# Expert phase schedule: one more expert pair issued inside the pipeline, a slot for each expert's product, router stages and expert sums spread differently

A Trainium2 kernel in raw Bass, reviewed for correctness before it was run.

## The reference

~~~python
import numpy as np
import jax
import jax.numpy as jnp
def _softmax(x, axis=-1):
    return jax.nn.softmax(x, axis=axis)
def _gelu(x):
    return jax.nn.gelu(x, approximate=True)
def _silu(x):
    return jax.nn.silu(x)
def _sigmoid(x):
    return jax.nn.sigmoid(x)
def _layernorm(x, axis=-1, eps=1e-05):
    m = jnp.mean(x, axis=axis, keepdims=True)
    v = jnp.var(x, axis=axis, keepdims=True)
    return (x - m) / jnp.sqrt(v + eps)
def _scatter_add(tgt, idx, src, axis=0):
    return tgt.at[idx].add(src)
def _segment_sum(src, seg, n):
    return jax.ops.segment_sum(src, seg, n)
kernel_name = 'mk_flamingo_gated_d1_seqx_r8_2be15c'
def setup_inputs(seed: int=0):
    np.random.seed(seed)
    _w = jnp.asarray
    def _rec_inputs():
        import jax
        import jax.numpy as jnp
        _rk = jax.random.key(seed)
        x = -0.0002928 + 1 * jax.random.normal(jax.random.fold_in(_rk, 1), (8, 128, 128), jnp.float32)
        _lenS = 128 - jax.random.randint(jax.random.fold_in(_rk, 7), (8,), 0, max(1, 128 // 4) + 1, jnp.int32)
        _lenS2 = 128 - jax.random.randint(jax.random.fold_in(_rk, 8), (8,), 0, max(1, 128 // 4) + 1, jnp.int32)
        _ctx_1024P = jax.random.normal(jax.random.fold_in(_rk, 11), (8, 16, 128), jnp.float32)
        _ctx_1024c = jax.random.dirichlet(jax.random.fold_in(_rk, 511), 0.3 * jnp.ones((16,), jnp.float32), (8, 128))
        _ctx_1024t = jnp.einsum('bsk,bkd->bsd', _ctx_1024c, _ctx_1024P)
        _ctx_1024t = _ctx_1024t * jax.lax.rsqrt(jnp.mean(jnp.square(_ctx_1024t)) + 1e-12) * 0.953939
        ctx_1024 = -1.39393e-06 + 0.999914 * (_ctx_1024t + 0.3 * jax.random.normal(jax.random.fold_in(_rk, 611), (8, 128, 128), jnp.float32))
        _g = jax.random.normal(jax.random.fold_in(_rk, 9001), (2, 1), jnp.float32)
        _g = jnp.sign(_g) * jnp.maximum(jnp.abs(_g), 1.0) + (_g == 0) * 1.0
        g_xattn = _g[0]
        g_ffn = _g[1]
        return (x, ctx_1024, g_xattn, g_ffn)
    x, ctx_1024, g_xattn, g_ffn = _rec_inputs()
    def _L0_xattn_setup():
        import jax, jax.numpy as jnp
        import numpy as np
        MODEL_DIM = 128
        NUM_HEADS = 16
        HEAD_DIM = MODEL_DIM // NUM_HEADS
        SCALE = HEAD_DIM ** (-0.5)
        key = jax.random.key(seed)
        ks = jax.random.split(key, 8)
        B, LQ, LC = (2, 256, 256)
        std = MODEL_DIM ** (-0.5)
        return {'query': jax.random.normal(ks[0], (B, LQ, MODEL_DIM), jnp.float32), 'context': jax.random.normal(ks[1], (B, LC, MODEL_DIM), jnp.float32), 'Wq': jax.random.normal(ks[2], (MODEL_DIM, MODEL_DIM), jnp.float32) * std, 'bq': jnp.zeros((MODEL_DIM,), jnp.float32), 'Wkv': jax.random.normal(ks[3], (MODEL_DIM, 2 * MODEL_DIM), jnp.float32) * std, 'bkv': jnp.zeros((2 * MODEL_DIM,), jnp.float32), 'Wout': jax.random.normal(ks[4], (MODEL_DIM, MODEL_DIM), jnp.float32) * std, 'bout': jnp.zeros((MODEL_DIM,), jnp.float32)}
    _L0_xattn_all = _L0_xattn_setup()
    _L0_xattn_in = {k: v for k, v in _L0_xattn_all.items() if k in ('Wq', 'bq', 'Wkv', 'bkv', 'Wout', 'bout')}
    del _L0_xattn_all
    def _L0_ffn_setup():
        import jax, jax.numpy as jnp
        import numpy as np
        TOP_K = 2
        EPS = 1e-09
        key = jax.random.key(seed)
        ks = jax.random.split(key, 6)
        B, T, D, H, E = (4, 256, 128, 256, 8)
        x = jax.random.normal(ks[0], (B, T, D), dtype=jnp.float32)
        Wg = jax.random.normal(ks[1], (E, D), dtype=jnp.float32) * 0.02
        W1 = jax.random.normal(ks[2], (E, 2 * H, D), dtype=jnp.float32) * 0.02
        b1 = jax.random.normal(ks[3], (E, 2 * H), dtype=jnp.float32) * 0.02
        Wo = jax.random.normal(ks[4], (D, H), dtype=jnp.float32) * 0.02
        bo = jax.random.normal(ks[5], (D,), dtype=jnp.float32) * 0.02
        return {'x': x, 'Wg': Wg, 'W1': W1, 'b1': b1, 'Wo': Wo, 'bo': bo}
    _L0_ffn_all = _L0_ffn_setup()
    _L0_ffn_in = {k: v for k, v in _L0_ffn_all.items() if k in ('Wg', 'W1', 'b1', 'Wo', 'bo')}
    del _L0_ffn_all
    return {'x': x, 'ctx_1024': ctx_1024, 'g_xattn': g_xattn, 'g_ffn': g_ffn, 'L0_xattn_Wq': _L0_xattn_in['Wq'], 'L0_xattn_bq': _L0_xattn_in['bq'], 'L0_xattn_Wkv': _L0_xattn_in['Wkv'], 'L0_xattn_bkv': _L0_xattn_in['bkv'], 'L0_xattn_Wout': _L0_xattn_in['Wout'], 'L0_xattn_bout': _L0_xattn_in['bout'], 'L0_ffn_Wg': _L0_ffn_in['Wg'], 'L0_ffn_W1': _L0_ffn_in['W1'], 'L0_ffn_b1': _L0_ffn_in['b1'], 'L0_ffn_Wo': _L0_ffn_in['Wo'], 'L0_ffn_bo': _L0_ffn_in['bo']}
def reference(x, ctx_1024, g_xattn, g_ffn, L0_xattn_Wq, L0_xattn_bq, L0_xattn_Wkv, L0_xattn_bkv, L0_xattn_Wout, L0_xattn_bout, L0_ffn_Wg, L0_ffn_W1, L0_ffn_b1, L0_ffn_Wo, L0_ffn_bo):
    import jax
    import jax.numpy as jnp
    def _L0_xattn_ref(query, context, Wq, bq, Wkv, bkv, Wout, bout):
        import jax, jax.numpy as jnp
        import numpy as np
        MODEL_DIM = 128
        NUM_HEADS = 16
        HEAD_DIM = MODEL_DIM // NUM_HEADS
        SCALE = HEAD_DIM ** (-0.5)
        B, LQ, _ = query.shape
        LC = context.shape[1]
        H, D = (NUM_HEADS, HEAD_DIM)
        q = query @ Wq + bq
        kv = context @ Wkv + bkv
        kv = kv.reshape(B, LC, H, D, 2)
        k = jnp.transpose(kv[..., 0], (0, 2, 1, 3))
        v = jnp.transpose(kv[..., 1], (0, 2, 1, 3))
        q = jnp.transpose(q.reshape(B, LQ, H, D), (0, 2, 1, 3))
        scores = jnp.einsum('bhid,bhjd->bhij', q, k) * SCALE
        attn = jax.nn.softmax(scores, axis=-1)
        out = jnp.einsum('bhij,bhjd->bhid', attn, v)
        out = jnp.transpose(out, (0, 2, 1, 3)).reshape(B, LQ, H * D)
        return out @ Wout + bout
    def _L0_ffn_ref(x, Wg, W1, b1, Wo, bo):
        import jax, jax.numpy as jnp
        import numpy as np
        TOP_K = 2
        EPS = 1e-09
        E = Wg.shape[0]
        gate_logits = jnp.einsum('btd,ed->bte', x, Wg)
        gate_scores = jax.nn.softmax(gate_logits, axis=-1)
        topk_val, topk_idx = jax.lax.top_k(gate_scores, TOP_K)
        topk_val = topk_val / (topk_val.sum(axis=-1, keepdims=True) + EPS)
        comb = (jax.nn.one_hot(topk_idx, E, dtype=x.dtype) * topk_val[..., None]).sum(axis=-2)
        out = jnp.zeros_like(x)
        for e in range(E):
            h = jnp.einsum('btd,hd->bth', x, W1[e]) + b1[e]
            a, b = jnp.split(h, 2, axis=-1)
            g = a * jax.nn.sigmoid(b)
            eo = jnp.einsum('bth,dh->btd', g, Wo) + bo
            out = out + eo * comb[..., e:e + 1]
        return out
    x = x + jnp.tanh(g_xattn[0]) * _L0_xattn_ref(_layernorm(x, axis=-1), ctx_1024, L0_xattn_Wq, L0_xattn_bq, L0_xattn_Wkv, L0_xattn_bkv, L0_xattn_Wout, L0_xattn_bout)
    x = x + jnp.tanh(g_ffn[0]) * _L0_ffn_ref(_layernorm(x, axis=-1), L0_ffn_Wg, L0_ffn_W1, L0_ffn_b1, L0_ffn_Wo, L0_ffn_bo)
    return x
_drawn_inputs = setup_inputs
def setup_inputs(seed=0):
    import zlib
    import numpy as np
    out = dict(_drawn_inputs(seed))
    spreads = {'L0_xattn_bq': (0.0, 0.456), 'L0_xattn_bkv': (0.0, 0.1), 'L0_xattn_bout': (0.0, 0.1)}
    factors = {'L0_ffn_Wg': 2.881, 'L0_ffn_b1': 26.724, 'L0_ffn_bo': 2.779}
    for name, (base, spread) in spreads.items():
        noise = np.random.default_rng([zlib.crc32(name.encode()), seed]).standard_normal(out[name].shape)
        drawn = base * np.exp(spread * noise) if base else spread * noise
        out[name] = jnp.asarray(drawn.astype(out[name].dtype))
    for name, factor in factors.items():
        out[name] = (out[name] * factor).astype(out[name].dtype)
    return out
~~~

## The kernel before

This version passed the check below.

Parts that the change does not touch are left out, as marked.

~~~python
import concourse.bass as bass
from concourse import mybir
from contextlib import ExitStack
def flamingo_gated_block(nc, x, ctx_in, g_xattn, g_ffn, Wq, bq, Wkv, bkv, Wout, bout, Wg, W1, b1, Wo, bo, out):
    fp32, fp32r, u32 = mybir.dt.float32, mybir.dt.float32r, mybir.dt.uint32
    ALU, ACT, AX = mybir.AluOpType, mybir.ActivationFunctionType, mybir.AxisListType
    T, P, D = x.shape
    NH = 16
    HD = D // NH
    NG = 4
    HG = NH // NG
    GP = P // NG
    SCALE = float(HD) ** -0.5
    NE, H2, _ = W1.shape
    NC = H2 // P
    HH = H2 // 2
    PH = HH // NC
    LN_EPS, TOP_EPS = 1e-5, 1e-9
    T0 = 2
    RB = 4
    PAIRS = NE // 2
    GL = 6
    es = ExitStack()
    with es:
        def sb(name, shape, dt=fp32):
            return es.enter_context(nc.sbuf_tensor(name, shape, dt))
        def sem(name):
            return es.enter_context(nc.semaphore(name))
        xs = sb("xs", [P, T, D])
        cs = sb("cs", [P, T, D])
        wq = sb("wq", [D, D])
        wkv = sb("wkv", [D, 2 * D])
        wout = sb("wout", [D, D])
        wo = sb("wo", [D, HH])
        wg = sb("wg", [NE, D])
        w1 = sb("w1", [P, NE, NC * D])
        b1s = sb("b1s", [P, NE, NC])
        bqk = sb("bqk", [D, 3])
        bvb = sb("bvb", [P, 2 * D])
        boutb = sb("boutb", [P, D])
        bob = sb("bob", [P, D])
        gates = sb("gates", [P, 2])
        ident = sb("ident", [P, P])
        head_mask = sb("head_mask", [P, HG])
        row_mask = sb("row_mask", [P, HG])
        ones_r = sb("ones_r", [P, NG, P], fp32r)
        group_mask = sb("group_mask", [P, NG])
        idle = sb("idle", [P, 512], mybir.dt.bfloat16)
        half_pow = sb("half_pow", [P, T])
        iota8 = sb("iota8", [P, NE])
        tanh_g = sb("tanh_g", [P, 2])
        wqk = sb("wqk", [D, 2, D])
        wv = sb("wv", [D, D])
        wout_t = sb("wout_t", [D, D])
        wo_t = sb("wo_t", [D, HH])
        woT = sb("woT", [P, 2, D])
        wgT = sb("wgT", [D, NE])
        bob_t = sb("bob_t", [P, D])
        stats = sb("stats", [P, T, 6])
        mv = sb("mv", [P, T, 2])
        var_eps = sb("var_eps", [P, T])
        rstd = sb("rstd", [P, T])
        xn = sb("xn", [P, 3, D])
        xcT = sb("xcT", [D, 2, 2 * P])
        qk = sb("qk", [D, 2, 2, P])
        qk_hi = sb("qk_hi", [D, 3, 2, P], fp32r)
# ... lines 67 to 103 left out
        wsum = sb("wsum", [P, NE, NC])
        w_copy = sb("w_copy", [P, D])
        w1b = sb("w1b", [P, NE, NC])
        w_hi = sb("w_hi", [D, NE, H2], fp32r)
        w_lo = sb("w_lo", [D, NE, H2], fp32r)
        sig = sb("sig", [P, 3, 2, HH])
        gl = sb("gl", [P, GL, HH])
        gacc = sb("gacc", [P, 2, HH])
        gsum = sb("gsum", [P, 2, HH])
        gb = sb("gb", [P, HH])
        bo_share = sb("bo_share", [P, RB, D])
        gT = sb("gT", [P, 2, 2, P])
        y = sb("y", [P, 2, D])
        ps = es.enter_context(nc.psum_tensor("ps", [P, 8, 512], fp32))
        MXB, SCB, PVB, AB, WB, OB = 0, 2, 4, 5, 6, 7
        d_x = [sem(f"d_x{n}") for n in range(2)]
        d_c = [sem(f"d_c{n}") for n in range(2)]
        d_w1 = [sem(f"d_w1_{n}") for n in range(4)]
        d_out = [sem(f"d_out{n}") for n in range(2)]
        d_g, d_wq, d_wkv, d_bqk, d_bv, d_bout, d_wout, d_wo, d_wg, d_bo, d_b1 = [
            sem(n) for n in ("d_g", "d_wq", "d_wkv", "d_bqk", "d_bv", "d_bout", "d_wout", "d_wo", "d_wg", "d_bo",
                             "d_b1")]
        (s_setup, s_AT, s_AP, s_MX, s_mT, s_SC, s_PV, s_OT, s_aT, s_OP, s_XT, s_RT, s_WT, s_FF, s_GT, s_WO) = [
            sem(n) for n in ("s_setup", "s_AT", "s_AP", "s_MX", "s_mT", "s_SC", "s_PV", "s_OT", "s_aT", "s_OP",
                             "s_XT", "s_RT", "s_WT", "s_FF", "s_GT", "s_WO")]
        (a_tanh, a_setup, a_xc, a_hi, a_exp, a_o, a_aT, a_xT, a_lg, a_re, a_wh, a_sum, a_sig, a_gT) = [
            sem(n) for n in ("a_tanh", "a_setup", "a_xc", "a_hi", "a_exp", "a_o", "a_aT", "a_xT", "a_lg", "a_re",
                             "a_wh", "a_sum", "a_sig", "a_gT")]
        (v_chain, v_masks, v_idle, v_wqk, v_var, v_xres, v_xn, v_qk, v_v, v_lo, v_max, v_mm, v_at, v_x1, v_var2, v_xn2,
         v_x2, v_route, v_comb, v_b1, v_wo, v_wl, v_woT, v_ones, v_g, v_gs, v_y) = [
            sem(n) for n in ("v_chain", "v_masks", "v_idle", "v_wqk", "v_var", "v_xres", "v_xn", "v_qk", "v_v", "v_lo",
                             "v_max", "v_mm", "v_at", "v_x1", "v_var2", "v_xn2", "v_x2", "v_route", "v_comb",
                             "v_b1", "v_wo", "v_wl", "v_woT", "v_ones", "v_g", "v_gs", "v_y")]
        (p_zero, p_ident, p_const, p_iota, p_rstd, p_km, p_qh, p_ql, p_rstd2, p_wa, p_acc, p_res) = [
            sem(n) for n in ("p_zero", "p_ident", "p_const", "p_iota", "p_rstd", "p_km", "p_qh", "p_ql", "p_rstd2", "p_wa",
                             "p_acc", "p_res")]
        block = es.enter_context(nc.Block())
        def bc(ap, n):
            return ap.unsqueeze(2).to_broadcast([ap.shape[0], ap.shape[1], n])
        def rep(ap, n):
            return ap.unsqueeze(1).to_broadcast([ap.shape[0], n, ap.shape[1]])
        def on(t):
            return 0 <= t < T
        BUSY = (5, 2, 5, 2, 3, 3, 5, 5, 5)
        EARLY = 6
        ROUTE = EARLY
        ROUTE_STAGES = 12
        steps = range(-2, T + 2)
        @block.sync
        def _(sp):
            xt = x.rearrange("t p d -> p t d")
            w1t = W1.rearrange("e (p c) d -> p e (c d)", c=NC)
            sp.dma_start(xs[:, 0:T0], xt[:, 0:T0]).then_inc(d_x[0], 16)
            sp.dma_start(wq[:, :], Wq).then_inc(d_wq, 16)
            sp.dma_start(bvb[:, :], bkv.partition_broadcast(P)).then_inc(d_bv, 16)
            sp.dma_start(xs[:, T0:T], xt[:, T0:T]).then_inc(d_x[1], 16)
            sp.dma_start(w1[:, 0:2, :], w1t[:, 0:2, :]).then_inc(d_w1[0], 16)
            sp.dma_start(boutb[:, :], bout.partition_broadcast(P)).then_inc(d_bout, 16)
            sp.dma_start(cs[:, T0:T], ctx_in.rearrange("t p d -> p t d")[:, T0:T]).then_inc(d_c[1], 16)
            sp.dma_start(b1s[:, :, :], b1.rearrange("e (p c) -> p e c", c=NC)).then_inc(d_b1, 16)
            sp.dma_start(wout[:, :], Wout).then_inc(d_wout, 16)
            sp.dma_start(bob[:, :], bo.partition_broadcast(P)).then_inc(d_bo, 16)
            sp.dma_start(wo[:, :], Wo).then_inc(d_wo, 16)
            sp.dma_start(wg[:, :], Wg).then_inc(d_wg, 16)
            for n in range(1, 4):
                sp.dma_start(w1[:, 2 * n:2 * n + 2, :], w1t[:, 2 * n:2 * n + 2, :]).then_inc(d_w1[n], 16)
            for t in range(T):
                sp.wait_ge(v_y, t + 1)
                sp.dma_start(out[t], y[:, t % 2, :]).then_inc(d_out[t % 2], 16)
            for n in range(2):
                sp.wait_ge(d_out[n], 16 * (T // 2))
        @block.gpsimd
        def _(pool):
            nc.gpsimd.memset(ident[:, :], 0.0).then_inc(p_zero, 1)
            pool.dma_start(gates[:, 0:1], g_xattn.partition_broadcast(P)).then_inc(d_g, 16)
            pool.dma_start(gates[:, 1:2], g_ffn.partition_broadcast(P)).then_inc(d_g, 16)
            pool.wait_ge(p_zero, 1)
            nc.gpsimd.affine_select(out=ident[:, :], in_=ident[:, :], compare_op=ALU.not_equal, fill=1.0, base=0,
                                    pattern=[[-1, P]], channel_multiplier=1).then_inc(p_ident, 1)
            nc.gpsimd.memset(half_pow[:, :], -0.5).then_inc(p_const, 1)
            pool.wait_ge(v_var, 1)
            pool.wait_ge(p_const, 1)
            nc.gpsimd.tensor_tensor(rstd[:, 0:T0], var_eps[:, 0:T0], half_pow[:, 0:T0], ALU.pow).then_inc(p_rstd, 1)
            nc.gpsimd.memset(v_pad[:, 0], 0.0).then_inc(p_const, 1)
            nc.gpsimd.memset(v_pad[:, 1:3], 0.0).then_inc(p_const, 1)
            nc.gpsimd.memset(neg_max[:, :, :], 0.0).then_inc(p_const, 1)
            pool.wait_ge(p_const, 4)
            nc.gpsimd.memset(v_pad[:, :, :, HD:HD + 1], 1.0).then_inc(p_const, 1)
            for e in range(NE):
                nc.gpsimd.memset(iota8[:, e:e + 1], float(e)).then_inc(p_iota, 1)
# ... lines 194 to 239 left out
            for t in range(T):
                if t == RB:
                    bias_residual(1)
                for e in range(1, NE - 2):
                    pool.wait_ge(v_g, NE * t + e + 1)
                    if e > 1:
                        pool.wait_ge(p_acc, (NE - 3) * t + e - 1)
                    nc.gpsimd.tensor_tensor(gacc[:, t % 2, :], gacc[:, t % 2, :], gl[:, e % GL, :],
                                            ALU.add).then_inc(p_acc, 1)
        @block.scalar
        def _(act):
# ... lines 251 to 269 left out
            def router_exp(b):
                act.wait_ge(v_route, ROUTE_STAGES * b + 2)
                nc.scalar.activation(pe8[:, :, :], lsub[:, :, :], ACT.Exp).then_inc(a_re, 1)
            def sigmoid(n):
                act.wait_ge(s_FF, n + 1)
                if n >= 3:
# ... lines 276 to 284 left out
                    act.wait_ge(s_WO, t - 1)
                nc.scalar.copy(gT[:, t % 2, :, :], ps[:, 6, 0:2 * P]).then_inc(a_gT, 1)
            for i in steps:
                if on(i + 2):
                    t = i + 2
                    act.wait_ge(s_AT, t + 1)
                    if t >= 2:
                        act.wait_ge(s_AP, t - 1)
                    nc.scalar.copy(xcT[:, t % 2, :], ps[:, AB, 0:2 * P]).then_inc(a_xc, 1)
                if on(i):
                    exp(i, 0)
                    exp(i, 1)
                if i > -2 and on(i + 2):
                    row_sum(i + 2, 0)
                if on(i + 2):
                    act.wait_ge(v_qk, t + 1)
                    if t >= 3:
                        act.wait_ge(s_SC, NG * (t - 2))
                        act.wait_ge(p_ql, t - 2)
                    nc.scalar.copy(qk_hi[:, t % 3, :, :], qk[:, t % 2, :, :]).then_inc(a_hi, 1)
                if i > -2 and on(i + 2):
                    row_sum(i + 2, 1)
                if on(i):
                    act.wait_ge(s_WT, i + 1)
                    nc.scalar.copy(w_hi[:, i, :], ps[:, WB, :]).then_inc(a_wh, 1)
                if i == T:
                    sigmoid(1)
                    sigmoid(2)
                if on(i - 1):
                    t = i - 1
                    act.wait_ge(s_aT, t + 1)
                    if t >= 2:
                        act.wait_ge(s_OP, t - 1)
                    nc.scalar.copy(attT[:, t % 2, :], ps[:, OB, 0:P]).then_inc(a_aT, 1)
                if on(i):
                    exp(i, 2)
                if i > -2 and on(i + 2):
                    row_sum(i + 2, 2)
                if i > -2 and on(i + 2):
                    row_sum(i + 2, 3)
                if on(i):
                    exp(i, 3)
                if i == T - 2:
                    router_exp(0)
                if i == T - 1:
                    sigmoid(0)
                if i == -2:
                    for c in range(NC):
                        row_sum(0, c)
                if i == T:
                    sigmoid(3)
                if on(i - 2):
                    t = i - 2
                    act.wait_ge(s_XT, t + 1)
                    if t >= 2:
                        act.wait_ge(s_RT, t - 1)
                        act.wait_ge(v_x2, t - 1)
                    nc.scalar.copy(xn2T[:, t % 2, :], ps[:, OB, 0:P]).then_inc(a_xT, 1)
                    if i >= T:
                        sigmoid(4 + i - T)
                    act.wait_ge(s_RT, t + 1)
                    nc.scalar.copy(lg[:, t, :], ps[:, OB, 0:NE]).then_inc(a_lg, 1)
                if on(i):
                    act.wait_ge(s_PV, NG * (i + 1))
                    if i >= 2:
                        act.wait_ge(s_OT, i - 1)
                    nc.scalar.copy(o_sb[:, i % 2, :, :], ps[:, PVB, :]).then_inc(a_o, 1)
            for n in range(EARLY, T * PAIRS):
                sigmoid(n)
                if n % PAIRS == 2:
                    hidden_out(n // PAIRS - 1)
                if n == ROUTE + 1:
                    router_exp(1)
            hidden_out(T - 1)
        @block.vector
        def _(dve):
            chain = [0]
            def link(ins):
                chain[0] += 1
                ins.then_inc(v_chain, 1)
                dve.wait_ge(v_chain, chain[0])
            def statistics(n, tiles):
                dve.wait_ge(d_x[n], 16)
                for t in tiles:
                    last = nc.vector.bn_stats(stats[:, t, :], xs[:, t, :])
                link(last)
                for t in tiles:
                    last = nc.vector.bn_aggr(mv[:, t, :], stats[:, t, :])
                link(last)
                nc.vector.tensor_scalar(var_eps[:, tiles[0]:tiles[-1] + 1], mv[:, tiles[0]:tiles[-1] + 1, 1],
                                        LN_EPS, None, ALU.add).then_inc(v_var, 1)
            nc.vector.memset(idle[:, :], 0.0).then_inc(v_idle, 1)
            statistics(0, range(0, T0))
            dve.wait_ge(p_ident, 1)
            nc.vector.tensor_reduce(head_mask[:, :], ident[:, :].rearrange("p (g r d) -> p r g d", g=NG, r=HG),
                                    AX.XY, ALU.add)
            nc.vector.tensor_reduce(row_mask[:, :], ident[:, :].rearrange("p (g c) -> p c g", g=NG)[:, 0:HG, :],
                                    AX.X, ALU.add).then_inc(v_masks, 1)
            link(nc.vector.tensor_reduce(group_mask[:, :], ident[:, :].rearrange("p (g c) -> p g c", g=NG),
                                         AX.X, ALU.add))
            nc.vector.tensor_copy(ones_r[:, :, :], bc(group_mask[:, :], P)).then_inc(v_ones, 1)
            def bias_shares(e):
                dve.wait_ge(a_sum, NC * (e + 1))
                if e == 0:
                    dve.wait_ge(d_b1, 16)
                link(nc.vector.tensor_tensor(w1b[:, e, :], b1s[:, e, :], wsum[:, e, :], ALU.subtract))
                nc.vector.tensor_scalar(w1b[:, e, :], w1b[:, e, :], 1.0 / D, None, ALU.mult).then_inc(v_b1, 1)
            def normalized(t):
                if t in (0, T0):
                    dve.wait_ge(p_rstd, 1 + (t == T0))
                if t >= 3:
                    dve.wait_ge(s_AT, t - 2)
                nc.vector.tensor_scalar(xn[:, t % 3, :], xs[:, t, :], mv[:, t, 0:1], rstd[:, t:t + 1],
                                        ALU.subtract, ALU.mult).then_inc(v_xn, 1)
            def maxima(t, g):
                dve.wait_ge(s_MX, NG * t + g + 1)
                if g == 0 and t >= 2:
                    dve.wait_ge(s_mT, t - 1)
                if g == 0 and t == 0:
                    dve.wait_ge(p_const, 4)
                nc.vector.tensor_reduce(neg_max[:, t % 2, GP * g:GP * g + HG],
                                        ps[:, MXB + g % 2, :].rearrange("p (r j) -> p r j", r=HG),
                                        AX.X, ALU.max, negate=True).then_inc(v_max, 1)
            def route(b, stages):
                t0 = RB * b
                L = lg[:, t0:t0 + RB, :]
                for k in stages:
# ... lines 412 to 421 left out
                    elif k == 3:
                        last = nc.vector.reciprocal(prec8[:, :], psum8[:, :])
                    elif k == 4:
                        last = nc.vector.tensor_tensor(pr8[:, :, :], pe8[:, :, :], bc(prec8[:, :], NE), ALU.mult)
                    elif k == 5:
                        for n in range(RB):
                            last = nc.vector.max(top8[:, n, :], pr8[:, n, :])
                    elif k == 6:
                        for n in range(RB):
                            nc.vector.max_index(idx8[:, n, :], top8[:, n, :], pr8[:, n, :])
                        last = nc.vector.tensor_tensor(s2[:, :], top8[:, :, 0], top8[:, :, 1], ALU.add)
                    elif k == 7:
                        nc.vector.tensor_copy(idxf[:, :, :], idx8[:, :, 0:2])
                        last = nc.vector.tensor_scalar(s2[:, :], s2[:, :], TOP_EPS, None, ALU.add)
                    elif k == 8:
                        if b == 0:
                            dve.wait_ge(p_iota, NE)
                        for n in range(2):
                            nc.vector.tensor_tensor(eq8[:, n, :, :], rep(iota8[:, :], RB), bc(idxf[:, :, n], NE),
                                                    ALU.is_equal)
                        last = nc.vector.reciprocal(r2[:, :], s2[:, :])
                    elif k == 9:
                        last = nc.vector.tensor_tensor(w2[:, :, :], top8[:, :, 0:2], bc(r2[:, :], 2), ALU.mult)
                    elif k == 10:
                        nc.vector.tensor_tensor(scomb[:, t0:t0 + RB], w2[:, :, 0], w2[:, :, 1], ALU.add)
                        for n in range(2):
                            last = nc.vector.tensor_tensor(eq8[:, n, :, :], eq8[:, n, :, :], bc(w2[:, :, n], NE),
                                                           ALU.mult)
                    else:
                        last = nc.vector.tensor_tensor(comb[:, t0:t0 + RB, :], eq8[:, 0, :, :], eq8[:, 1, :, :],
                                                       ALU.add)
                    last.then_inc(v_route, 1)
            def gated(n):
                t = n // PAIRS
                if n in (0, RB * PAIRS):
                    dve.wait_ge(v_route, ROUTE_STAGES * (n // (RB * PAIRS) + 1))
                dve.wait_ge(a_sig, n + 1)
                for e in (2 * (n % PAIRS), 2 * (n % PAIRS) + 1):
                    if e == 0:
                        dst = gacc[:, t % 2, :]
                        if t >= 2:
                            dve.wait_ge(v_gs, t - 1)
                    else:
                        dst = gl[:, e % GL, :]
                        if e == 1 and t >= 1:
                            dve.wait_ge(p_acc, (NE - 3) * t)
                        if e > GL:
                            dve.wait_ge(p_acc, (NE - 3) * t + e - GL)
                    h4 = ps[:, 2 * (n % 3) + e % 2, :].rearrange("p (c h) -> p c h", c=NC)
                    nc.vector.scalar_tensor_tensor(
                        dst.rearrange("p (c h) -> p c h", c=NC), h4[:, :, 0:PH], comb[:, t, e:e + 1],
                        sig[:, n % 3, e % 2, :].rearrange("p (c h) -> p c h", c=NC),
                        ALU.mult, ALU.mult).then_inc(v_g, 1)
            def experts_sum(t):
                dve.wait_ge(v_g, NE * (t + 1))
                link(nc.vector.tensor_tensor(gb[:, :], gl[:, (NE - 2) % GL, :], gl[:, (NE - 1) % GL, :], ALU.add))
                dve.wait_ge(p_acc, (NE - 3) * (t + 1))
                if t >= 2:
                    dve.wait_ge(s_GT, t - 1)
                nc.vector.tensor_tensor(gsum[:, t % 2, :], gb[:, :], gacc[:, t % 2, :], ALU.add).then_inc(v_gs, 1)
            def result(t):
                if t % RB == 0:
                    dve.wait_ge(p_res, 2 * (t // RB + 1))
                dve.wait_ge(s_WO, t + 1)
                if t >= 2:
                    dve.wait_ge(d_out[t % 2], 16 * (t // 2))
                nc.vector.tensor_tensor(y[:, t % 2, :], ps[:, 7, 0:D], x1[:, t, :], ALU.add).then_inc(v_y, 1)
            normalized(0)
            normalized(1)
            dve.wait_ge(d_wq, 16)
            nc.vector.tensor_scalar(wqk[:, 0, :], wq[:, :], SCALE, None, ALU.mult)
            dve.wait_ge(d_wkv, 16)
            kv = wkv[:, :].rearrange("p (d two) -> p two d", two=2)
            nc.vector.tensor_copy(wqk[:, 1, :], kv[:, 0, :])
            nc.vector.tensor_copy(wv[:, :], kv[:, 1, :]).then_inc(v_wqk, 1)
            dve.wait_ge(d_bqk, 32)
            link(nc.vector.tensor_scalar(bqk[:, 0:1], bqk[:, 0:1], SCALE, None, ALU.mult))
            for i in steps:
                if i == 1:
                    dve.wait_ge(s_setup, 1)
                    nc.vector.tensor_copy(woT[:, :, :], ps[:, OB, 0:2 * P].rearrange("p (k d) -> p k d", k=2))
                    nc.vector.tensor_copy(wgT[:, :], ps[:, OB, 2 * P:2 * P + NE]).then_inc(v_woT, 1)
                if on(i + 1):
                    maxima(i + 1, 0)
                    maxima(i + 1, 1)
                if i == -1:
                    normalized(2)
                if on(i - 1):
                    t = i - 1
                    dve.wait_ge(s_OT, t + 1)
                    o = ps[:, OB, :].rearrange("p (h c) -> p h c", c=GP)
                    if t >= 2:
# ... lines 514 to 517 left out
                if i == T - 2:
                    route(0, range(0, 2))
                if i == T - 1:
                    route(0, range(2, 8))
                if i == T:
                    gated(1)
                if on(i + 2):
                    t = i + 2
# ... lines 526 to 569 left out
                    ins = nc.vector.tensor_tensor(x1[:, t, :], ps[:, OB, 0:D], x1[:, t, :], ALU.add)
                    ins.then_inc(v_x1, 1)
                    dve.wait_ge(v_x1, t + 1)
                    link(nc.vector.bn_stats(stats2[:, t % 2, :], x1[:, t, :]))
                    link(nc.vector.bn_aggr(mv2[:, t % 2, :], stats2[:, t % 2, :]))
                    nc.vector.tensor_scalar(var2[:, t % 2:t % 2 + 1], mv2[:, t % 2, 1:2], LN_EPS, None,
                                            ALU.add).then_inc(v_var2, 1)
                if i == T - 1:
                    route(0, range(8, ROUTE_STAGES))
                if i == T:
                    gated(2)
                if on(i + 1):
                    t = i + 1
                    dve.wait_ge(s_mT, t + 1)
                    if t >= 2:
                        dve.wait_ge(s_SC, NG * (t - 1))
                    nc.vector.tensor_tensor(max_m[:, t % 2, :, :], rep(ps[:, WB, 0:P], HG), bc(row_mask[:, :], P),
                                            ALU.mult).then_inc(v_mm, 1)
                if i == -1:
                    dve.wait_ge(a_tanh, 1)
                    dve.wait_ge(d_bout, 16)
                    link(nc.vector.tensor_scalar(boutb[:, :], boutb[:, :], tanh_g[:, 0:1], None, ALU.mult))
                    link(nc.vector.tensor_tensor(x1[:, :, :], xs[:, :, :], rep(boutb[:, :], T), ALU.add))
                if on(i + 4) and i > -2:
                    normalized(i + 4)
                if on(i - 1):
                    t = i - 1
                    dve.wait_ge(p_rstd2, t + 1)
                    if t >= 2:
                        dve.wait_ge(s_XT, t - 1)
                    nc.vector.tensor_scalar(xn2[:, t % 2, :], x1[:, t, :], mv2[:, t % 2, 0:1],
                                            rstd2[:, t % 2:t % 2 + 1], ALU.subtract, ALU.mult).then_inc(v_xn2, 1)
                if i == T:
                    gated(3)
                if on(i - 2):
                    t = i - 2
                    dve.wait_ge(a_xT, t + 1)
                    link(nc.vector.tensor_scalar(x_hi[:, t, :], xn2T[:, t % 2, :], 1.0, None, ALU.add))
                    nc.vector.scalar_tensor_tensor(x_lo[:, t, :], xn2T[:, t % 2, :], 1.0,
                                                   x_hi[:, t, :].bitcast(fp32), ALU.add,
                                                   ALU.subtract).then_inc(v_x2, 1)
                if i == T - 1:
                    gated(0)
                if i == T:
                    experts_sum(0)
                    gated(4)
                if i == T + 1:
                    gated(5)
            for n in range(EARLY, T * PAIRS):
                gated(n)
                if n % PAIRS == PAIRS - 1:
                    experts_sum(n // PAIRS)
                    result(n // PAIRS - 1)
                if ROUTE <= n < RB * PAIRS:
                    k = n - ROUTE
                    route(1, (k,) if k < 8 else range(2 * k - 8, 2 * k - 6))
            result(T - 1)
        @block.tensor
        def _(pe):
            mm = nc.tensor.matmul
            def max_scores(t, g):
                n = NG * t + g
                if g == 0:
                    pe.wait_ge(p_km, t + 1)
                    if t == 0:
                        pe.wait_ge(v_ones, 1)
                if n >= 2:
                    pe.wait_ge(v_max, n - 1)
                r = slice(GP * g, GP * (g + 1))
                mm(ps[:, MXB + g % 2, :], qk_hi[r, t % 3, 0, :], k_hi_m[r, t % 2, :, :], start=True,
                   stop=True).then_inc(s_MX, 1)
            def scores(t, g):
                n = NG * t + g
                if n >= 2:
                    pe.wait_ge(a_exp, n - 1)
                if g == 0:
                    pe.wait_ge(p_ql, t + 1)
                r = slice(GP * g, GP * (g + 1))
                o = ps[:, SCB + g % 2, :]
                mm(o, qk_hi[r, t % 3, 1, :], q_hi_m[r, t % 3, :, :], start=True, stop=False)
                mm(o, qk_hi[r, t % 3, 1, :], q_lo_m[r, t % 3, :, :], start=False, stop=False)
                mm(o, qk_lo[r, t % 3, 1, :], q_hi_m[r, t % 3, :, :], start=False, stop=False)
                if g == 0:
                    pe.wait_ge(v_mm, t + 1)
                mm(o, ones_r[:, g, :], max_m[:, t % 2, :, :], start=False, stop=True).then_inc(s_SC, 1)
            def weighted(t, g):
                pe.wait_ge(a_exp, NG * t + g + 1)
                if g == 0 and t >= 1:
                    pe.wait_ge(a_o, t)
                for r in range(HG):
                    last = mm(ps[GP * r:GP * (r + 1), PVB, P * g:P * (g + 1)], v_pad[:, t % 3, HG * g + r, :],
                              probs[:, t % 2, g, P * r:P * (r + 1)], start=True, stop=True)
                last.then_inc(s_PV, 1)
            def experts(n):
                t, j = n // PAIRS, n % PAIRS
                if j == 0:
                    pe.wait_ge(v_x2, t + 1)
                if n == 0:
                    pe.wait_ge(v_max, NG * T)
                if n == 1:
# ... lines 670 to 682 left out
            def down(t):
                pe.wait_ge(a_gT, t + 1)
                if t == 0:
                    pe.wait_ge(a_lg, T)
                else:
                    pe.wait_ge(v_y, t)
                for k in range(2):
# ... lines 690 to 705 left out
            for i in steps:
# ... lines 707 to 717 left out
                if i == T:
                    experts(1)
                if on(i):
                    scores(i, 0)
# ... lines 722 to 736 left out
                if i == T:
                    experts(2)
                if on(i):
                    scores(i, 1)
# ... lines 741 to 745 left out
                        pe.wait_ge(v_wqk, 1)
                    xT, cT = xcT[:, t % 2, 0:P], xcT[:, t % 2, P:2 * P]
                    mm(ps[:, AB, 0:P], wqk[:, 0, :], xT, start=True, stop=True)
                    mm(ps[:, AB, P:2 * P], wqk[:, 1, :], cT, start=True, stop=True)
                    mm(ps[:, AB, 2 * P:3 * P], cT, wv[:, :], start=True, stop=True).then_inc(s_AP, 1)
                    if t < 2:
                        keep_busy(BUSY[2 + 2 * t])
                if on(i + 1):
                    max_scores(i + 1, 2)
                if on(i):
                    pe.wait_ge(p_wa, i + 1)
                    pe.wait_ge(v_mm, i + 1)
                    for c in range(NC):
                        last = nc.tensor.transpose(ps[:, WB, P * c:P * (c + 1)],
                                                   w1[:, i, D * c:D * (c + 1)], ident[:, :])
                    last.then_inc(s_WT, 1)
                if on(i - 1):
                    t = i - 1
                    pe.wait_ge(v_at, t + 1)
                    nc.tensor.transpose(ps[:, OB, 0:P], att[:, t % 2, :], ident[:, :]).then_inc(s_aT, 1)
                if i == T:
                    experts(3)
                if on(i):
                    scores(i, 2)
                    weighted(i, 1)
                if on(i + 1):
                    max_scores(i + 1, 3)
                if i == -1:
                    keep_busy(BUSY[6])
                if on(i - 1):
                    t = i - 1
                    pe.wait_ge(a_aT, t + 1)
                    if t == 0:
                        pe.wait_ge(v_xres, 1)
                    mm(ps[:, OB, 0:D], attT[:, t % 2, :], wout_t[:, :], start=True, stop=True).then_inc(s_OP, 1)
                if i == -1:
                    keep_busy(BUSY[7])
                if on(i):
                    scores(i, 3)
                    weighted(i, 2)
                if i == T - 1:
                    experts(0)
                if on(i - 2):
                    t = i - 2
                    if on(i - 1):
                        pe.wait_ge(v_x1, i)
                    if t >= 1:
                        pe.wait_ge(a_lg, t)
                    pe.wait_ge(v_xn2, t + 1)
                    nc.tensor.transpose(ps[:, OB, 0:P], xn2[:, t % 2, :], ident[:, :]).then_inc(s_XT, 1)
                if on(i + 1):
                    t = i + 1
                    pe.wait_ge(v_max, NG * (t + 1))
                    if t >= 1:
                        pe.wait_ge(v_wl, t)
                    nc.tensor.transpose(ps[:, WB, 0:P], neg_max[:, t % 2, :], ident[:, :]).then_inc(s_mT, 1)
                if i == -1:
                    keep_busy(BUSY[8])
                if on(i):
                    weighted(i, 3)
                if i >= T:
                    experts(4 + i - T)
                if on(i - 2):
                    pe.wait_ge(a_xT, i - 1)
                    mm(ps[:, OB, 0:NE], xn2T[:, i % 2, :], wgT[:, :], start=True, stop=True).then_inc(s_RT, 1)
                if i == 0:
                    pe.wait_ge(v_wo, 1)
                    for k in range(2):
                        nc.tensor.transpose(ps[:, OB, k * D:(k + 1) * D], wo_t[:, k * P:(k + 1) * P], ident[:, :])
                    pe.wait_ge(d_wg, 16)
                    nc.tensor.transpose(ps[:, OB, 2 * P:2 * P + NE], wg[:, :], ident[0:NE, 0:NE]).then_inc(s_setup, 1)
            for n in range(EARLY, T * PAIRS):
                experts(n)
                if n % PAIRS == 2:
                    turn(n // PAIRS - 1)
                if n % PAIRS == 3:
                    down(n // PAIRS - 1)
            turn(T - 1)
            down(T - 1)
_INS = ["x", "ctx_1024", "g_xattn", "g_ffn", "L0_xattn_Wq", "L0_xattn_bq", "L0_xattn_Wkv", "L0_xattn_bkv",
        "L0_xattn_Wout", "L0_xattn_bout", "L0_ffn_Wg", "L0_ffn_W1", "L0_ffn_b1", "L0_ffn_Wo", "L0_ffn_bo"]
def kernel(**inputs):
    import numpy as np
    import concourse.bacc as bacc
    from concourse.bass_utils import run_bass_kernel_spmd
    nc = bacc.Bacc("TRN2", target_bir_lowering=False, num_devices=1)
    arrays, args = {}, []
    for name in _INS:
        a = np.ascontiguousarray(inputs[name])
        arrays[f"in_{name}"] = a
        args.append(nc.dram_tensor(f"in_{name}", a.shape, mybir.dt.from_np(a.dtype), kind="ExternalInput").ap())
    shape = inputs["x"].shape
    out = nc.dram_tensor("out", shape, mybir.dt.float32, kind="ExternalOutput").ap()
    flamingo_gated_block(nc, *args, out)
    r = run_bass_kernel_spmd(nc, [arrays], core_ids=[0])
    return r.results[0]["out"]
~~~

## The change

The change pulls more of the mixture-of-experts work under the tail of the attention pipeline: `EARLY` goes from 6 to 7, so pairs 0 to 6 are issued inside the `steps` loop on TensorE, ScalarE and VectorE. `GL = NE - 1` gives each non-accumulator expert its own slot in `gl`, so VectorE waits only for GpSimd's add of the same expert one tile earlier. `experts_sum` moves behind the first pair of the next tile, giving GpSimd time to finish. The second router batch is spread by the `ROUTE` table over pairs 8 to 14, ahead of its first use at pair 16.

~~~diff
--- before.py
+++ after.py
@@ -18,9 +18,9 @@
     LN_EPS, TOP_EPS = 1e-5, 1e-9
     T0 = 2
     RB = 4
     PAIRS = NE // 2
-    GL = 6
+    GL = NE - 1
     es = ExitStack()
     with es:
         def sb(name, shape, dt=fp32):
             return es.enter_context(nc.sbuf_tensor(name, shape, dt))
@@ -144,10 +144,11 @@
             return ap.unsqueeze(1).to_broadcast([ap.shape[0], n, ap.shape[1]])
         def on(t):
             return 0 <= t < T
         BUSY = (5, 2, 5, 2, 3, 3, 5, 5, 5)
-        EARLY = 6
-        ROUTE = EARLY
+        EARLY = 7
+        ROUTE = {EARLY + 1: (2, 3), EARLY + 2: (4, 5), EARLY + 3: (6,), EARLY + 4: (7,), EARLY + 5: (8,),
+                 EARLY + 6: (9, 10), EARLY + 7: (11,)}
         ROUTE_STAGES = 12
         steps = range(-2, T + 2)
         @block.sync
         def _(sp):
@@ -325,36 +326,37 @@
                 if on(i):
                     exp(i, 3)
                 if i == T - 2:
                     router_exp(0)
-                if i == T - 1:
-                    sigmoid(0)
                 if i == -2:
                     for c in range(NC):
                         row_sum(0, c)
                 if i == T:
                     sigmoid(3)
+                    sigmoid(4)
                 if on(i - 2):
                     t = i - 2
                     act.wait_ge(s_XT, t + 1)
                     if t >= 2:
                         act.wait_ge(s_RT, t - 1)
                         act.wait_ge(v_x2, t - 1)
                     nc.scalar.copy(xn2T[:, t % 2, :], ps[:, OB, 0:P]).then_inc(a_xT, 1)
                     if i >= T:
-                        sigmoid(4 + i - T)
+                        sigmoid(5 + i - T)
                     act.wait_ge(s_RT, t + 1)
                     nc.scalar.copy(lg[:, t, :], ps[:, OB, 0:NE]).then_inc(a_lg, 1)
                 if on(i):
                     act.wait_ge(s_PV, NG * (i + 1))
                     if i >= 2:
                         act.wait_ge(s_OT, i - 1)
                     nc.scalar.copy(o_sb[:, i % 2, :, :], ps[:, PVB, :]).then_inc(a_o, 1)
+                if i == T - 1:
+                    sigmoid(0)
             for n in range(EARLY, T * PAIRS):
                 sigmoid(n)
                 if n % PAIRS == 2:
                     hidden_out(n // PAIRS - 1)
-                if n == ROUTE + 1:
+                if n == EARLY:
                     router_exp(1)
             hidden_out(T - 1)
         @block.vector
         def _(dve):
@@ -462,12 +464,10 @@
                         if t >= 2:
                             dve.wait_ge(v_gs, t - 1)
                     else:
                         dst = gl[:, e % GL, :]
-                        if e == 1 and t >= 1:
-                            dve.wait_ge(p_acc, (NE - 3) * t)
-                        if e > GL:
-                            dve.wait_ge(p_acc, (NE - 3) * t + e - GL)
+                        if t >= 1 and e < NE - 2:
+                            dve.wait_ge(p_acc, (NE - 3) * (t - 1) + e)
                     h4 = ps[:, 2 * (n % 3) + e % 2, :].rearrange("p (c h) -> p c h", c=NC)
                     nc.vector.scalar_tensor_tensor(
                         dst.rearrange("p (c h) -> p c h", c=NC), h4[:, :, 0:PH], comb[:, t, e:e + 1],
                         sig[:, n % 3, e % 2, :].rearrange("p (c h) -> p c h", c=NC),
@@ -610,20 +610,23 @@
                                                    ALU.subtract).then_inc(v_x2, 1)
                 if i == T - 1:
                     gated(0)
                 if i == T:
+                    gated(4)
                     experts_sum(0)
-                    gated(4)
+                    gated(5)
                 if i == T + 1:
-                    gated(5)
+                    gated(6)
+                    route(1, range(0, 2))
             for n in range(EARLY, T * PAIRS):
                 gated(n)
+                if n in ROUTE:
+                    route(1, ROUTE[n])
+                if n % PAIRS == 0:
+                    experts_sum(n // PAIRS - 1)
                 if n % PAIRS == PAIRS - 1:
-                    experts_sum(n // PAIRS)
                     result(n // PAIRS - 1)
-                if ROUTE <= n < RB * PAIRS:
-                    k = n - ROUTE
-                    route(1, (k,) if k < 8 else range(2 * k - 8, 2 * k - 6))
+            experts_sum(T - 1)
             result(T - 1)
         @block.tensor
         def _(pe):
             mm = nc.tensor.matmul
@@ -786,8 +789,10 @@
                 if i == T - 1:
                     experts(0)
                 if on(i - 2):
                     t = i - 2
+                    if i == T:
+                        experts(4)
                     if on(i - 1):
                         pe.wait_ge(v_x1, i)
                     if t >= 1:
                         pe.wait_ge(a_lg, t)
@@ -803,9 +808,9 @@
                     keep_busy(BUSY[8])
                 if on(i):
                     weighted(i, 3)
                 if i >= T:
-                    experts(4 + i - T)
+                    experts(5 + i - T)
                 if on(i - 2):
                     pe.wait_ge(a_xT, i - 1)
                     mm(ps[:, OB, 0:NE], xn2T[:, i % 2, :], wgT[:, :], start=True, stop=True).then_inc(s_RT, 1)
                 if i == 0:
~~~

## The check

The check is the build for the chip, then a run in the instruction-level simulator with its race detector on. The run must end, and the outputs must be finite and agree with the reference within bounds. The ways it can end:

A. it passes
B. a data race: two accesses to the same memory (SBUF, PSUM or DRAM) that nothing orders, a PSUM bank conflict among them
C. a semaphore race: a wait that different increments can meet, or an increment or clear that is not ordered with a wait and can change what the wait sees
D. deadlock or hang: instructions wait on each other for ever, whether the build finds the cycle, the simulator stops, or the run times out
E. NaN or inf turns up in an output or on the way
F. wrong values: finite, but they differ from the reference by more than the check allows
G. a read of memory that was never written or still holds another tile's data, or an access out of bounds
H. the build refuses the kernel: no space, an operand or instruction that the hardware rules do not allow, or a check of the builder such as low-precision accumulation
I. the chip stops the program with an error

## The review, before the run

Constants: T=8, NE=8, PAIRS=4, RB=4, NG=4, so there are 32 pairs; `EARLY` is now 7 and `GL` is 7.

**Issue lists per engine.**
- TensorE issues `experts(0)` at i=7, then 1, 2, 3, 4, 5 at i=8 and 6 at i=9. The tail loop continues from 7, so no pair is missing.
- ScalarE issues `sigmoid` 0, then 1 to 5, then 6, then 7 onward. Complete.
- VectorE issues `gated` 0, then 1 to 5, then 6, then 7 onward. Complete.

**Work hung on the tail loops (least trust).** These loops also issue per-tile work keyed on `n % PAIRS`.
- TensorE has `if n % PAIRS == 2: turn(n // PAIRS - 1)`. With the old start of 6, n=6 gave `turn(0)`. With the new start of 7, the first match is n=10, which gives `turn(1)`. No added line calls `turn(0)`.
- ScalarE has the same condition for `hidden_out(n // PAIRS - 1)`. `hidden_out(0)` was issued at n=6 and is now never issued.
- `down(0)` hangs on n=7 (`n % PAIRS == 3`) and is still issued, directly after `experts(7)`.

Consequence by semaphore:
- `down(0)` begins with `pe.wait_ge(a_gT, t + 1)`, so it needs a_gT >= 1. Only `hidden_out` increments a_gT, and its first call is now `hidden_out(1)`, after `sigmoid(10)`.
- ScalarE passes `sigmoid(7)` and `router_exp(1)`. It then stops in `sigmoid(8)` at `act.wait_ge(s_FF, n + 1)`, which needs 9. TensorE has delivered pairs 0 to 7, so s_FF is 8. `experts(8)` stands behind `down(0)`.
- VectorE finishes `gated(7)` and stops in `result(0)` at `dve.wait_ge(s_WO, t + 1)`, because `down(0)` has not run.
- GpSimd can finish tile 1's adds, then waits for v_g = 18, which needs `gated(8)`.
- Sync waits for v_y >= 1.

TensorE waits on ScalarE and ScalarE waits on TensorE, so nothing can move. Even without the block, tile 0's transposed hidden state would never be produced, and the counts of `s_GT` and `a_gT` would end at 7 instead of 8.

**gl slots.** Experts 1 to 6 use slots 1 to 6 and expert 7 uses slot 0. GpSimd reads e=1..5, and after (t, e) p_acc is 5t+e. The wait `(NE - 3) * (t - 1) + e` is exactly the previous tile's read of that slot. Slots 6 and 0 are read only by `experts_sum`, through `link`, before `gated(4t+3)` rewrites them. Safe.

**gacc.** `gated(4t)` waits v_gs >= t-1, which means `experts_sum(t-2)`. That was issued after `gated(4(t-1))`, so it comes earlier in the same queue. Safe.

**gsum.** The wait s_GT >= t-1 for t>=2 is unchanged, but the missing `turn(0)` shifts that count by one as well.

**Router batch 1.** Stages 0 and 1 run at i=9, then 2–3, 4–5, 6, 7, 8, 9–10 and 11 at n=8..14. That is 12 increments, so v_route is 24 before `gated(16)`. `router_exp(1)` needs 14, which is reached after `gated(6)`. Safe.

**Early steps.** At i=8 `experts(4)` reuses banks 2 and 3 after `gated(1)`, which VectorE issues before the `x1` add. `sigmoid(4)` before the `xn2T` copy matches `experts(4)` before the transpose. The wait inside `experts` is not shown; it was already needed for pair 4 before. `sigmoid(0)` after the `o_sb` copy blocks nothing, since `gated(0)` is VectorE's last item at i=7. No cycle or race is seen before pair 7.

**Space and layout.** `gl` grows by 1 KiB per partition, a small addition. Dtypes, shapes and numerics are unchanged.

Chances: A 1%, B 2%, C 1%, D 94%, E 0.5%, F 0.5%, G 0.5%, H 0.4%, I 0.1%.
Forecast: D.

## The result

The version deadlocked.

~~~text
DeadlockException: Deadlock detected!
simulate(): machine quiescent with 7 timeline(s) still parked — deadlock:
  core 0 I-1259: parked on SemWait { wait: SyncWait { sync_type: semaphore, id: 136, ant_name: Some("s_WO"), wait_mode: sem_ge_imm, wait_value: Some(1), wait_reg: None }, receive_overhead_ns: 7 }
  core 0 I-1261: parked on DeviceAcquire { device: Engine { engine: DVE, component: WAIT_STAGE }, role: OTHER, parts: DeviceParts { mask: 65535, mode: 0 } }
  core 0 I-2246: parked on SemWait { wait: SyncWait { sync_type: semaphore, id: 150, ant_name: Some("a_gT"), wait_mode: sem_ge_imm, wait_value: Some(1), wait_reg: None }, receive_overhead_ns: 12 }
  core 0 I-230: parked on SemWait { wait: SyncWait { sync_type: semaphore, id: 175, ant_name: Some("v_g"), wait_mode: sem_ge_imm, wait_value: Some(18), wait_reg: None }, receive_overhead_ns: 35 }
  core 0 I-232: parked on DeviceAcquire { device: Engine { engine: Pool, component: WAIT_STAGE }, role: OTHER, parts: DeviceParts { mask: 65535, mode: 0 } }
  core 0 I-663: parked on SemWait { wait: SyncWait { sync_type: semaphore, id: 134, ant_name: Some("s_FF"), wait_mode: sem_ge_imm, wait_value: Some(9), wait_reg: None }, receive_overhead_ns: 4 }
  core 0 I-68: parked on SemWait { wait: SyncWait { sync_type: semaphore, id: 177, ant_name: Some("v_y"), wait_mode: sem_ge_imm, wait_value: Some(1), wait_reg: None }, receive_overhead_ns: 0 }
  Core 0: PE waits for ACT, ACT waits for PE.
  Core 0: PE is stuck at I-2246 (EventSemaphore, just before kernel.py:693): a_gT (Sem150) is 0 and must be >= 1. ACT I-672 (TensorCopy, kernel.py:287) would add 1, but comes 7 instructions after I-663, where ACT is stuck; 6 more instructions would add to it.
  Core 0: ACT is stuck at I-663 (EventSemaphore, just before kernel.py:279): s_FF (Sem134) is 8 and must be >= 9. PE I-2256 (Matmult, kernel.py:684) would add 1, but comes 9 instructions after I-2246, where PE is stuck; 23 more instructions would add to it.
  Core 0: PL is stuck at I-230 (TensorTensor, kernel.py:248): v_g (Sem175) is 16 and must be >= 18. DVE I-1262 (TensorScalarPtr, kernel.py:471) would add 1, but comes 2 instructions after I-1259, where DVE is stuck; 47 more instructions would add to it.
  Core 0: SP is stuck at I-68 (DMACopy, kernel.py:173): v_y (Sem177) is 0 and must be >= 1. DVE I-1259 (TensorTensor, kernel.py:488) would add 1, but DVE is stuck at it; 7 more instructions would add to it.
[cut]
~~~

## The repair

A later version passed the same check. Against the failing version:

~~~diff
--- before.py
+++ after.py
@@ -338,18 +338,20 @@
                     act.wait_ge(s_XT, t + 1)
                     if t >= 2:
                         act.wait_ge(s_RT, t - 1)
                         act.wait_ge(v_x2, t - 1)
                     nc.scalar.copy(xn2T[:, t % 2, :], ps[:, OB, 0:P]).then_inc(a_xT, 1)
                     if i >= T:
                         sigmoid(5 + i - T)
                     act.wait_ge(s_RT, t + 1)
                     nc.scalar.copy(lg[:, t, :], ps[:, OB, 0:NE]).then_inc(a_lg, 1)
+                if i == T + 1:
+                    hidden_out(0)
                 if on(i):
                     act.wait_ge(s_PV, NG * (i + 1))
                     if i >= 2:
                         act.wait_ge(s_OT, i - 1)
                     nc.scalar.copy(o_sb[:, i % 2, :, :], ps[:, PVB, :]).then_inc(a_o, 1)
                 if i == T - 1:
                     sigmoid(0)
             for n in range(EARLY, T * PAIRS):
                 sigmoid(n)
@@ -807,18 +809,20 @@
                 if i == -1:
                     keep_busy(BUSY[8])
                 if on(i):
                     weighted(i, 3)
                 if i >= T:
                     experts(5 + i - T)
                 if on(i - 2):
                     pe.wait_ge(a_xT, i - 1)
                     mm(ps[:, OB, 0:NE], xn2T[:, i % 2, :], wgT[:, :], start=True, stop=True).then_inc(s_RT, 1)
+                if i == T + 1:
+                    turn(0)
                 if i == 0:
                     pe.wait_ge(v_wo, 1)
                     for k in range(2):
                         nc.tensor.transpose(ps[:, OB, k * D:(k + 1) * D], wo_t[:, k * P:(k + 1) * P], ident[:, :])
                     pe.wait_ge(d_wg, 16)
                     nc.tensor.transpose(ps[:, OB, 2 * P:2 * P + NE], wg[:, :], ident[0:NE, 0:NE]).then_inc(s_setup, 1)
             for n in range(EARLY, T * PAIRS):
                 experts(n)
                 if n % PAIRS == 2:
~~~

## Which parts matter

Each of these was run through the same check:

- only the part of the repair at lines 347 to 347 (from `if on(i):`) of the failing version: deadlocked, as before
- only the part of the repair at lines 816 to 816 (from `if i == 0:`) of the failing version: deadlocked, as before

## Why

**The cause.** `EARLY` went from 6 to 7. The tail loops on TensorE, ScalarE and VectorE all start with `for n in range(EARLY, T * PAIRS):`, and more than expert pairs hangs on `n`. On TensorE the loop holds `if n % PAIRS == 2:` with `turn(n // PAIRS - 1)`. On ScalarE the same condition holds `hidden_out(n // PAIRS - 1)`.

With PAIRS = 4, the old first trip n=6 matched and issued `turn(0)` and `hidden_out(0)`. The new loops start at n=7, so the first match is n=10, which issues number 1. Pair 6 was moved into the `steps` loop by `experts(5 + i - T)` and its counterparts, but the tile-0 work tied to trip 6 was not moved with it.

**How the stop comes about, in code order.**
- TensorE: `experts(7)`, then `down(0)` at n=7, then `experts(8)`. `down(0)` opens with `pe.wait_ge(a_gT, t + 1)`, so it needs a_gT >= 1.
- ScalarE: `sigmoid(7)`, `router_exp(1)`, `sigmoid(8)`, `sigmoid(9)`, `sigmoid(10)`, then `hidden_out(1)`, now the first increment of a_gT. `sigmoid(8)` needs `s_FF` >= 9, which `experts(8)` supplies.

So TensorE in `down(0)` waits for ScalarE's `hidden_out(1)`, which stands behind `sigmoid(8)`. ScalarE in `sigmoid(8)` waits for TensorE's `experts(8)`, which stands behind `down(0)`. The tool says the same: "PE waits for ACT, ACT waits for PE."

**The counts fit.**
- a_gT is 0. One instruction plus "6 more" would add to it: seven calls where eight tiles need eight.
- `s_FF` is 8. One plus "23 more" makes 24, the pairs 8 to 31.
- `v_g` is 16, the two experts of pairs 0 to 7. GpSimd's first add of tile 2 needs 8·2 + 1 + 1 = 18.
- VectorE is parked on `s_WO` >= 1 in `result(0)`, and sync on `v_y` >= 1. Both fit `down(0)` never getting past its first wait; the increment of `s_WO` itself is in lines left out.

**The repair.** It issues `hidden_out(0)` on ScalarE and `turn(0)` on TensorE at `i == T + 1`, the last trip of `steps`. This puts back the missing calls ahead of `down(0)`. It is a cure: a_gT gets its eighth increment and tile 0's transposed hidden state is produced again, and the whole version passed the check.

Both calls are needed; each part alone deadlocked. With `turn(0)` alone, a_gT still has no increment before `hidden_out(1)`. With `hidden_out(0)` alone, the likely stop is its wait for `s_GT` from `turn(0)`, but that wait is in lines left out and the report of that run is not printed.

**Not involved.** The repair leaves `GL = NE - 1`, the new `p_acc` wait, the `ROUTE` table, the moved `experts_sum` and the moved `sigmoid(0)`, `sigmoid(4)` and `experts(4)` as they were, and it passed.

**Not settled.** The evidence does not show whether other positions for the two calls would also pass. The exact report of the two half-repairs is also unknown.

## On a chip

The kernel would hang on a chip too: the two waits are real semaphore waits in the TensorE and ScalarE instruction streams, and nothing else issues the missing increment. The Trainium skill's "Debugging Trainium Hangs" names an unsatisfiable set of semaphore waits as a cause of kernel hangs, which end in an execution timeout. No chip run is shown.

## The review in hindsight

The forecast was right, and so was the mechanism. The deciding step was to list what the tail loops issue besides expert pairs and to evaluate the condition at the new start: "With the old start of 6, n=6 gave `turn(0)`. With the new start of 7, the first match is n=10, which gives `turn(1)`."

The review first found that pairs 0 to 31 were all issued on the three engines, and did not stop there. It then worked out where each engine would stand. All five places agree with the tool: a_gT >= 1 on TensorE, `s_FF` >= 9 on ScalarE, `s_WO` on VectorE, `v_g` = 18 on GpSimd and `v_y` >= 1 on sync.

Its clearances of the `gl` slots, `gacc` and the second router batch were not contradicted, since the repaired version keeps those lines and passes.

## What to carry to other kernels

When a loop's start is moved because some trips are issued elsewhere, list everything the body does on the dropped trips, above all calls guarded by a condition on the loop index. Evaluate each condition at the old and the new first trip, on every engine that shares the bound. Then count each semaphore's increments over the whole kernel against its highest wait: here a_gT had seven where eight were needed. Here the producer call `turn(0)` and the consumer call `hidden_out(0)` both had to be put back, since either one alone still deadlocked.
